# A change to a kernel

A Trainium2 kernel in raw Bass. Each change is traced through the code before it is run; then its result is given, and at the end why.

## The inputs

The reference program's inputs, by name, type and shape:

~~~text
L0_attn_hidden_states: float32 [8, 512, 256]
L0_attn_Wq: float32 [256, 384]
L0_attn_Wk: float32 [256, 384]
L0_attn_Wv: float32 [256, 384]
L0_attn_Wa: float32 [256, 6]
L0_attn_Wb: float32 [256, 6]
L0_attn_Wg: float32 [256, 384]
L0_attn_Wo: float32 [384, 256]
L0_attn_conv_q: float32 [384, 4]
L0_attn_conv_k: float32 [384, 4]
L0_attn_conv_v: float32 [384, 4]
L0_attn_rms_w: float32 [64]
L0_ffn_centroids: float32 [16, 256]
L0_ffn_gate_bias: float32 [16]
L0_ffn_wg_s: float32 [256, 256]
L0_ffn_wu_s: float32 [256, 256]
L0_ffn_wd_s: float32 [256, 256]
L0_ffn_wg: float32 [16, 256, 128]
L0_ffn_wu: float32 [16, 256, 128]
L0_ffn_wd: float32 [16, 128, 256]
L1_attn_W_K: float32 [16, 128, 256]
L1_attn_W_Q: float32 [16, 128, 256]
L1_attn_W_V: float32 [16, 128, 256]
L1_attn_W_O: float32 [256, 2048]
L1_ffn_lut: float32 [16]
L1_ffn_gate_idx: int32 [688, 256]
L1_ffn_up_idx: int32 [688, 256]
L1_ffn_down_idx: int32 [256, 688]
~~~

## The kernel

This version passes the check below. Parts that the changes do not touch are left out, as marked.

~~~python
from contextlib import ExitStack
import math
import numpy as np
import concourse.bass as bass
from concourse import mybir
ALU = mybir.AluOpType
ACT = mybir.ActivationFunctionType
F32 = mybir.dt.float32
F32R = mybir.dt.float32r
BF16 = mybir.dt.bfloat16
I32 = mybir.dt.int32
AX_X = mybir.AxisListType.X
P = 128
NB, T, D = 8, 512, 256
NT = T // P
KD = D // P
HEADS0, PAIRS = 6, 32
HALF = HEADS0 * PAIRS // 2
TAPS = 4
EPS = 1e-5
NEXP, NSHARED = 16, 2
# ... lines 22 to 27 stand in the diff
INTER_PAD = -(-INTER // P) * P
NM = INTER_PAD // P
LUTN = 16
FW = KD * INTER_PAD * 2 + NM * D
LC = FW // NB
# ... lines 33 to 36 left out
PI_MAX = 3.1415925
RSQRT_SEED = float(0x5F3759DF)
START = 1
# ... lines 40 to 53 stand in the diff
        causal = sb("causal", [P, P], BF16)
        half_pi = sb("half_pi", [P, 1])
        fws = sb("fws", [P, FW])
        xin = sb("xin", [P, NT, D])
        xr = sb("xr", [P, NT, D])
        xn = sb("xn", [P, NT, D])
# ... lines 60 to 96 left out
        mask = sb1("mask", [P, NT, NE])
        sg = [sb1(f"sg{i}", [P, T]) for i in range(2)]
        act = [sb1(f"act{i}", [P, T]) for i in range(2)]
        stage1.close()
        def split(name, shape):
# ... lines 102 to 113 stand in the diff
        negmax = sb("negmax", [P, NT])
        rsum = sb("rsum", [P, NT])
        rinv = sb("rinv", [P, NT])
        fsg = [sb(f"fsg{i}", [P, T]) for i in range(2)]
        ft = [sb(f"ft{i}", [P, T]) for i in range(2)]
        fa2 = split("fa2", [P, NM, T])
        def ffn_weights(part):
            w = fw2[part]
            return (w[:, 0:KD * INTER_PAD].rearrange("p (k n) -> p k n", k=KD),
                    w[:, KD * INTER_PAD:2 * KD * INTER_PAD].rearrange("p (k n) -> p k n", k=KD),
                    w[:, 2 * KD * INTER_PAD:].rearrange("p (m n) -> p m n", m=NM))
        s_const = sem("consts_loaded")
        s_made = sem("consts_made")
# ... lines 127 to 132 stand in the diff
        s_x1free = sem("x_taken_stage2")
        s_st1 = sem("x1_stored")
        s_st2 = sem("out_stored")
        s_kept1 = sem("residual_stored_stage1")
        s_xn = [sem(f"ln{n}_normalised") for n in range(4)]
        s_hTp = [sem(f"ln{n}_transposed") for n in range(4)]
        s_hTa = [sem(f"ln{n}_copied_by_scalar") for n in range(4)]
        s_hTv = [sem(f"ln{n}_copied_by_vector") for n in range(4)]
        s_lnc = [sem(f"ln{n}_chain") for n in range(4)]
        s_xdone = [sem(f"sublayer{n}_added") for n in range(4)]
# ... lines 143 to 167 left out
        s_up = sem("expert_up_product")
        s_silu = sem("expert_silu")
        s_act = sem("expert_activation")
        s_dn = sem("expert_down_product")
# ... lines 172 to 184 stand in the diff
        s_kl = sem("k_split")
        s_vh = sem("v_high")
        s_vl = sem("v_split")
# ... lines 188 to 196 left out
        s_o = sem("out_product_bank")
        s_ob = sem("out_product_added")
# ... lines 199 to 201 left out
        s_fg = sem("ffn_gate_product")
        s_fu = sem("ffn_up_product")
# ... lines 204 to 210 left out
        def rows(ap):
            return ap.rearrange("(n p) d -> p n d", p=P)
# ... lines 213 to 219 left out
        def prob_at(j):
            return ((0, 0), (1, 0), (2, 0), (1, 3 * P))[j]
        @block.sync
        def _(sp):
            for dst, src in ((w0s, w0), (wabs, wab), (cws, cw), (invfs, invf), (rmsws, rmsw), (wo0s, wo0),
# ... lines 225 to 230 stand in the diff
                sp.wait_ge(s_up, b * NE + START)
                for p in range(2):
                    sp.dma_start(wgu[p][:], wexp[p][:, 0:2 * D]).then_inc(s_w[p], 16)
                sp.wait_ge(s_dn, b * NE + START)
                for p in range(2):
                    sp.dma_start(wdn[p][:], wexp[p][:, 2 * D:]).then_inc(s_wd[p], 16)
                with sp.Fori(1, NE // 2) as i:
                    for p in range(2):
                        w = wexp[bass.ds(2 * i + p, 1), :, :].rearrange("a p n -> (a p) n")
                        sp.wait_ge(s_up, b * NE + 2 * i + p - 1 + START)
                        sp.dma_start(wgu[p][:], w[:, 0:2 * D]).then_inc(s_w[p], 16)
# ... lines 242 to 255 stand in the diff
                pool.sem_inc(s, START)
            pool.memset(ident[:], 0.0).then_inc(s_made, 1)
            pool.memset(ident_bf[:], 0.0).then_inc(s_made, 1)
# ... lines 259 to 271 left out
                               pattern=[[PAIRS, 3]], channel_multiplier=-1).then_inc(s_made2, 1)
            with pool.Fori(0, NB) as b:
                pool.wait_ge(s_acc, (b + 1) * NE + START)
# ... lines 275 to 300 stand in the diff
            sc.wait_ge(s_made2, 5)
            def layer_norm_copy(n, b):
                sc.wait_ge(s_hTp[n], b + 1)
                sc.activation(hT[:, 0, :], bank[0][:], ACT.Copy).then_inc(s_hTa[n], 1)
            with sc.Fori(0, NB) as b:
                layer_norm_copy(0, b)
                for hf in range(2):
                    for j, dst in enumerate((al, be, ge, go)):
                        sc.wait_ge(s_pa, b * 8 + hf * 4 + j + 1)
                        if j < 2:
                            sc.activation(dst[:, hf, :], bank[4 + j][0:HALF, :], ACT.Tanh, scale=0.5).then_inc(s_ga, 1)
                        else:
                            sc.activation(dst[:, hf, :], bank[4 + j][0:HALF, :], ACT.Silu).then_inc(s_ga, 1)
# ... lines 314 to 329 left out
                sc.activation(aff[:], bia[:], ACT.Exp, scale=-1.0).then_inc(s_ex, 1)
                for e in (0, 1):
                    sc.wait_ge(s_gu, b * NE + e + 1)
                    sc.activation(sg[e][:], bank[e][:], ACT.Silu).then_inc(s_silu, 1)
                with sc.Fori(2, NE, 2) as e:
                    for p in range(2):
                        sc.wait_ge(s_gu, b * NE + e + (p + 1))
                        sc.wait_ge(s_act, b * NE + e + (p - 1))
# ... lines 338 to 365 stand in the diff
                        for i in tiles:
                            ins = sc.activation(pr[:, i, 0:(i + 1) * P], score(i), ACT.Exp, bias=negmax[:, i:i + 1],
                                                accum_out=rsum[:, i:i + 1])
                    ins.then_inc(s_e, 1)
                def high_probs(g):
                    for n in range(3):
                        sc.wait_ge(s_t, 3 * g + n + 1)
                        high(p2[0][:, n, 0:PROB_COLS[n]], bank[2 + n][:, 0:PROB_COLS[n]], s_ph)
# ... lines 374 to 406 stand in the diff
                        sc.wait_ge(s_fm, b * NM + m - 1)
                    sc.activation(fsg[m % 2][:], bank[m % 2][:], ACT.Silu).then_inc(s_fs, 1)
                silu(0)
                for m in range(NM):
                    if m + 1 < NM:
# ... lines 412 to 424 stand in the diff
            v.memset(fws[:], 0.0)
            for k in range(KD):
                for j in range(2):
# ... lines 428 to 439 left out
            def layer_norm(n, b, src):
                done = [0]
                def link(ins):
                    done[0] += 1
                    ins.then_inc(s_lnc[n], 1)
                    v.wait_ge(s_lnc[n], b * LN_LINKS + done[0])
                for i in range(NT):
                    ins = v.bn_stats(stats[:, i, :], src[:, i, :])
                link(ins)
                v.tensor_tensor(mv[:, :, 0], stats[:, :, 1], stats[:, :, 4], ALU.add)
                v.tensor_tensor(rt[:, 0:NT], stats[:, :, 1], stats[:, :, 4], ALU.subtract)
                link(v.tensor_tensor(mv[:, :, 1], stats[:, :, 2], stats[:, :, 5], ALU.add))
                v.tensor_scalar(mv[:, :, 0], mv[:, :, 0], 0.5, None, ALU.mult)
                v.tensor_scalar(mv[:, :, 1], mv[:, :, 1], 1.0 / D, EPS, ALU.mult, ALU.add)
                link(v.tensor_tensor(rt[:, 0:NT], rt[:, 0:NT], rt[:, 0:NT], ALU.mult))
# ... lines 455 to 460 stand in the diff
                ins.then_inc(s_xn[n], 1)
# ... lines 462 to 471 stand in the diff
                    v.tensor_tensor(at(parts[1]), src, high_, ALU.subtract).then_inc(done, 1)
                else:
                    v.scalar_tensor_tensor(at(parts[1]), src, scale, high_, ALU.mult, ALU.subtract).then_inc(done, 1)
            with v.Fori(0, NB) as b:
                v.wait_ge(s_x0, (b + 1) * 16)
                layer_norm(0, b, xin)
                done = [0]
                def link(ins):
                    done[0] += 1
                    ins.then_inc(s_l0, 1)
                    v.wait_ge(s_l0, b * L0_LINKS + done[0])
                def conv_tile(n, dst, hf, quant, first):
                    v.wait_ge(s_pv, b * 8 + n + 1)
                    src = bank[n % 4][0:HALF, :]
# ... lines 486 to 498 left out
                for hf in range(2):
                    conv_tile(4 * hf + 0, ang, hf, 0, True)
                    conv_tile(4 * hf + 1, ang, hf, 1, False)
                    a, n_ = ang[:, hf, :], turns[:, hf, :]
# ... lines 503 to 509 left out
                for hf in range(2):
# ... lines 511 to 522 left out
                    v.tensor_tensor_scan(oo[h], al[h], t3[h], 0.0, ALU.mult, ALU.add).then_inc(s_scan, 1)
# ... lines 524 to 543 left out
                v.wait_ge(s_kept1, b + START)
# ... lines 545 to 547 left out
                ins.then_inc(s_x0free, 1)
                v.wait_ge(s_x0free, b + 1 + START)
# ... lines 550 to 562 left out
                for turn in range(2):
# ... lines 564 to 569 left out
                    dst = pick if turn == 0 else r2
# ... lines 571 to 585 left out
                def activate(g, p):
                    v.wait_ge(s_silu, g + 1)
                    v.wait_ge(s_up, g + 1 + START)
                    v.tensor_tensor(act[p][:], sg[p][:], bank[2 + p][:], ALU.mult).then_inc(s_act, 1)
                def accumulate(g, e, p):
                    v.wait_ge(s_dn, g + 1 + START)
                    v.wait_ge(s_acc, g + START)
# ... lines 593 to 595 left out
                    ins.then_inc(s_acc, 1)
                def lut_step(g, e):
                    v.tensor_scalar(ftmp[:], fidxs[:, bass.ds(b * LC, LC)], lutks[:, bass.ds(e, 1)],
                                    luts[:, bass.ds(e, 1)], ALU.is_equal, ALU.mult).then_inc(s_lut, 1)
                    v.wait_ge(s_lut, 2 * g + 1 + START)
                    v.tensor_tensor(fws[:, bass.ds(b * LC, LC)], fws[:, bass.ds(b * LC, LC)], ftmp[:],
                                    ALU.add).then_inc(s_lut, 1)
                activate(b * NE, 0)
                with v.Fori(0, NE - 2, 2) as e:
                    for p in range(2):
                        g = b * NE + e + p
                        v.wait_ge(s_lut, 2 * g + START)
# ... lines 608 to 610 left out
                activate(b * NE + NE - 1, 1)
                accumulate(b * NE + NE - 2, NE - 2, 0)
                accumulate(b * NE + NE - 1, NE - 1, 1)
# ... lines 614 to 636 stand in the diff
                        for i in tiles:
                            ins = v.tensor_reduce(negmax[:, i:i + 1], score(i), AX_X, ALU.max, negate=True)
                        ins.then_inc(s_mx, 1)
                def low_probs(g):
                    for n in range(3):
                        v.wait_ge(s_ph, 3 * g + n + 1)
                        low(p2, bank[2 + n][:, 0:PROB_COLS[n]], s_pl, lambda part: part[:, n, 0:PROB_COLS[n]])
                def low_z(g):
                    v.wait_ge(s_zh, g + 1)
                    low(z2, bank[0][:], s_zl)
                def invert_sums(g):
                    v.wait_ge(s_ob, g + START)
# ... lines 649 to 654 stand in the diff
                        for i in (2 * n, 2 * n + 1):
# ... lines 656 to 663 stand in the diff
                    if not last:
# ... lines 665 to 683 stand in the diff
                    if m >= 2:
                        v.wait_ge(s_fa, b * NM + m - 1)
                    v.tensor_tensor(ft[m % 2][:], fsg[m % 2][:], bank[2 + m % 2][:], ALU.mult).then_inc(s_fm, 1)
                def ffn_low(m):
                    v.wait_ge(s_fh, b * NM + m + 1)
                    low(fa2, ft[m % 2][:], s_fa, lambda part: part[:, m, :])
# ... lines 690 to 692 left out
                        ffn_product(m + 1)
                    ffn_low(m)
# ... lines 695 to 715 stand in the diff
            def project(dst, w):
                for k in range(KD):
                    ins = mm(dst, w(k), hT[:, k, :], start=(k == 0), stop=(k == KD - 1))
                return ins
            with pe.Fori(0, NB) as b:
                layer_norm_transpose(0, b)
                for hf in range(2):
# ... lines 723 to 728 left out
                    for kind, j, w in plan:
                        if hf == 1:
                            pe.wait_ge(s_cv if kind == "v" else s_ga, b * 8 + j + 1)
                        dst = bank[j if kind == "v" else 4 + j][0:HALF, :]
                        project(dst, w).then_inc(s_pv if kind == "v" else s_pa, 1)
                pe.wait_ge(s_cv, b * 8 + 8)
                for hf in range(2):
                    pe.wait_ge(s_sq, b * 2 + hf + 1)
                    for i in range(NT):
                        dst = bank[2][:, i * HEADS0 + 3 * hf:i * HEADS0 + 3 * hf + 3]
# ... lines 739 to 749 left out
                for i in range(NT):
                    dst = bank[6 + i // 2][:, (i % 2) * D:(i % 2 + 1) * D]
# ... lines 752 to 764 left out
                def gate_up(g, p, nload):
                    pe.wait_ge(s_w[p], nload * 16)
# ... lines 767 to 769 left out
                    project(bank[2 + p][:], lambda k: wgu[p][:, D + k * P:D + (k + 1) * P]).then_inc(s_up, 1)
                def gate_up_first(g, p, nload):
                    pe.wait_ge(s_w[p], nload * 16)
                    pe.wait_ge(s_lgc, b + 1)
                    project(bank[p][:], lambda k: wgu[p][:, k * P:(k + 1) * P]).then_inc(s_gu, 1)
                    project(bank[2 + p][:], lambda k: wgu[p][:, D + k * P:D + (k + 1) * P]).then_inc(s_up, 1)
                def down(g, p, nload):
                    pe.wait_ge(s_wd[p], nload * 16)
# ... lines 778 to 781 left out
                    ins.then_inc(s_dn, 1)
# ... lines 783 to 785 left out
                with pe.Fori(0, NE // 2 - 1) as i:
                    for p in (1, 0):
                        g = b * NE + 2 * i + (2 - p)
                        gate_up(g + 1, 1 - p, b * (NE // 2) + i + 2)
                        pe.wait_ge(s_acc, g - 1 + START)
                        down(g, p, b * (NE // 2) + i + (1 if p else 2))
                pe.wait_ge(s_acc, b * NE + NE - 2 + START)
                down(b * NE + NE - 1, 1, b * (NE // 2) + NE // 2)
            def mm3(dst, w, x, start, stop):
                mm(dst, w[0], x[0], start=start, stop=False)
                mm(dst, w[0], x[1], start=False, stop=False)
# ... lines 797 to 819 stand in the diff
                    for tiles in SCORE_BANKS:
                        for i in tiles:
                            dst = score(i)
                            mm3(dst, parts(q2, lambda t: t[:, i * P:(i + 1) * P]),
                                parts(k2, lambda t: t[:, 0:(i + 1) * P]), True, False)
                            ins = mm(dst[:, i * P:(i + 1) * P], ident_bf[:], causal[:], start=False, stop=True)
                        ins.then_inc(s_s, 1)
                def transpose_probs(g):
                    pe.wait_ge(s_e, g + 1)
                    for tiles in PROB_TILES:
                        for j in tiles:
                            n, c = prob_at(j)
                            for i in range(j, NT):
# ... lines 833 to 896 stand in the diff
_OUT = (NB, T, D)
def kernel(**inputs):
    import concourse.bacc as bacc
    from concourse.bass_utils import run_bass_kernel_spmd
    a = {k: np.asarray(v) for k, v in inputs.items()}
# ... lines 902 to 905 left out
    wq, wk, wv, wg = (a["L0_attn_W" + c] for c in "qkvg")
    w0 = np.stack([halves(wq, 0), halves(wk, 0), halves(wv, 0), halves(wv, 1), halves(wg, 0), halves(wg, 1)], 1)
    w0 = kt(w0.reshape(D, -1)).reshape(P, KD, 6, 2, HALF)
    wab = kt(np.concatenate([a["L0_attn_Wa"], a["L0_attn_Wb"]], 1)).reshape(P, KD, 2, HEADS0)
    cq, ck, cv = (a["L0_attn_conv_" + c].T for c in "qkv")
    cw = np.stack([halves(cq, 0), halves(ck, 0), halves(cv, 0), halves(cv, 1)])
    cw = cw.transpose(3, 0, 2, 1)
    invf = np.tile((1.0 / 10000.0 ** (np.arange(0, 64, 2, dtype=np.float32) / np.float32(64))).astype(np.float32), 3)
    rw = np.tile(a["L0_attn_rms_w"].reshape(PAIRS, 2), (3, 1))
    wo0 = a["L0_attn_Wo"].reshape(2, HALF, 2, D).transpose(1, 0, 2, 3)
    cent = kt(a["L0_ffn_centroids"].T)
    gb = np.tile(a["L0_ffn_gate_bias"], (P, NT, 1))
    gate = np.concatenate([a["L0_ffn_wg"], a["L0_ffn_wg_s"].reshape(D, NSHARED, P).transpose(1, 0, 2)])
    up = np.concatenate([a["L0_ffn_wu"], a["L0_ffn_wu_s"].reshape(D, NSHARED, P).transpose(1, 0, 2)])
    down = np.concatenate([a["L0_ffn_wd"], a["L0_ffn_wd_s"].reshape(NSHARED, P, D)])
    def ekt(w):
        return w.reshape(NE, KD, P, P).transpose(0, 2, 1, 3).reshape(NE, P, D)
# ... lines 923 to 931 stand in the diff
    fidx = np.concatenate([kt(padded(gi).T).reshape(P, -1), kt(padded(ui).T).reshape(P, -1),
                           padded(di.T).reshape(NM, P, D).transpose(1, 0, 2).reshape(P, -1)], 1)
# ... lines 934 to 940 stand in the diff
        arr = np.ascontiguousarray(arr)
        arrays[f"in_{name}"] = arr
        args.append(nc.dram_tensor(f"in_{name}", arr.shape, mybir.dt.from_np(arr.dtype), kind="ExternalInput").ap())
    args.append(nc.dram_tensor("out_x", _OUT, F32, kind="ExternalOutput").ap())
    two_layer_program(nc, *args)
    r = run_bass_kernel_spmd(nc, [arrays], core_ids=[0])
    return r.results[0]["out_x"]
~~~

## The check

Each version is built for the chip and then run in the instruction-level simulator with its race detector on. The run must end, and the outputs must be finite and agree with the reference within bounds. A version can fail by a data race, a semaphore race, a deadlock, NaN or inf, wrong values, a read of memory that it has not written, or a refusal by the build. The simulator fills memory that was never written with NaN and refuses most reads of bytes that still belong to an earlier tile.

## Change 1, to the kernel above

~~~diff
--- before.py
+++ after.py
@@ -22,6 +22,8 @@
 NE = NEXP + NSHARED
 SHARED_RATIO = 0.1
 NH, DH = 16, 128
+NPAIR = NH // 2
+QUADS = NH // 4 - 1
 SCALE = 1.0 / math.sqrt(DH)
 NEG = -1e10
 INTER = 688
@@ -40,14 +42,14 @@
 LN_LINKS = 14
 L0_LINKS = 50
 RC_LINKS = 19
-def two_layer_program(nc, x_in, w0, wab, cw, invf, rmsw, wo0, cent, gbias, wexp, iota16, lutk, wqkvo, fidx, lut, out):
+def two_layer_program(nc, x_in, w0, wab, cw, invf, rmsw, wo0, cent, gbias, wexp, iota16, lutk, wpair, fidx, lut, out):
     ctx = ExitStack()
     with ctx:
         def sb(name, shape, dt=F32):
             return ctx.enter_context(nc.sbuf_tensor(name, shape, dt))
         def sem(name):
             return ctx.enter_context(nc.semaphore(name))
-        x1 = nc.dram_tensor("x1_between_stages", [NB, T, D], F32, kind="Internal").ap()
+        x1 = nc.dram_tensor("x1_between_stages", [NB + 1, T, D], F32, kind="Internal").ap()
         bank = [ctx.enter_context(nc.psum_tensor(f"bank{i}", [P, 512], F32)) for i in range(8)]
         ident = sb("ident", [P, P])
         ident_bf = sb("ident_bf", [P, P], BF16)
@@ -102,12 +104,15 @@
             return [sb(f"{name}_{part}", shape, F32R) for part in ("high", "low")]
         fw2 = split("fw2", [P, FW])
         h2 = split("h2", [P, KD, T])
-        wraw = [sb(f"wraw{i}", [P, 4 * D]) for i in range(2)]
-        wqkv2 = [split(f"wqkv{i}", [P, 3, KD, DH]) for i in range(2)]
+        f2 = split("f2", [P, KD, T])
+        wraw = [sb(f"wraw{i}", [P, 6 * D]) for i in range(2)]
+        wraw_o = [sb(f"wraw_o{i}", [P, 2, D]) for i in range(2)]
+        wqk2 = [split(f"wqk{i}", [P, 2, KD, DH]) for i in range(2)]
+        wv2 = [split(f"wv{i}", [P, KD, 2 * DH]) for i in range(2)]
         wo2 = [split(f"wo{i}", [P, D]) for i in range(2)]
         q2 = split("q2", [P, T])
         k2 = split("k2", [P, T])
-        v2 = [split(f"v2{i}", [P, NT, DH]) for i in range(2)]
+        v2 = [split(f"v2{i}", [P, NT, 2, DH]) for i in range(2)]
         pr = sb("pr", [P, NT, T])
         p2 = split("p2", [P, 3, T])
         z2 = split("z2", [P, T])
@@ -127,6 +132,7 @@
         s_made2 = sem("consts_selected")
         s_setup = sem("setup_by_vector")
         s_set = sem("setup_chain")
+        s_pad = sem("extra_batch_stored")
         s_x0 = sem("x_loaded_stage1")
         s_x0free = sem("x_taken_stage1")
         s_x1 = sem("x_loaded_stage2")
@@ -172,13 +178,17 @@
         s_acc = sem("expert_added")
         s_lut = sem("lut_chain")
         s_wr = [sem(f"head_weights_loaded{i}") for i in range(2)]
-        s_wqh = sem("head_qkv_weights_high")
+        s_wro = [sem(f"out_weights_loaded{i}") for i in range(2)]
+        s_wrv = [sem(f"v_weights_loaded{i}") for i in range(2)]
+        s_wqh = sem("head_qk_weights_high")
+        s_wvh = sem("pair_v_weights_high")
+        s_wv = sem("pair_v_weights_split")
         s_woh = sem("head_out_weights_high")
-        s_wq = sem("head_qkv_weights_split")
+        s_wq = sem("head_qk_weights_split")
         s_wo = sem("head_out_weights_split")
         s_q = sem("q_product")
         s_k = sem("k_product")
-        s_v = sem("v_product")
+        s_v = sem("v_half_product")
         s_qh = sem("q_high")
         s_ql = sem("q_split")
         s_kh = sem("k_high")
@@ -225,6 +235,7 @@
                              (cents, cent), (gbiass, gbias), (iotas, iota16), (lutks, lutk), (luts, lut),
                              (fidxs, fidx)):
                 sp.dma_start(dst[:], src).then_inc(s_const, 16)
+            sp.dma_start(x1[NB, :, :], x_in[0, :, :]).then_inc(s_pad, 16)
             with sp.Fori(0, NB) as b:
                 sp.wait_ge(s_x0free, b + START)
                 sp.dma_start(xin[:], rows(x_in[bass.ds(b, 1), :, :].rearrange("a t d -> (a t) d"))).then_inc(s_x0, 16)
@@ -242,14 +253,34 @@
                         sp.wait_ge(s_dn, b * NE + 2 * i + p - 1 + START)
                         sp.dma_start(wdn[p][:], w[:, 2 * D:]).then_inc(s_wd[p], 16)
             sp.wait_ge(s_st1, 16 * NB)
+            sp.wait_ge(s_pad, 16)
+            sp.wait_ge(s_lut, 2 * NB * NE + START)
+            def pair_weights(p, w):
+                return ((s_wr[p], wraw[p][:, 0:4 * D], w[:, 0:4 * D]),
+                        (s_wrv[p], wraw[p][:, 4 * D:6 * D], w[:, 4 * D:6 * D]),
+                        (s_wro[p], wraw_o[p][:].rearrange("p h d -> p (h d)"), w[:, 6 * D:]))
+            def reload_pair(n, p, w):
+                qk, v_, o = pair_weights(p, w)
+                sp.wait_ge(s_wq, 2 * n - 2)
+                sp.dma_start(qk[1], qk[2]).then_inc(qk[0], 16)
+                sp.wait_ge(s_wv, n - 1)
+                sp.dma_start(v_[1], v_[2]).then_inc(v_[0], 16)
+                sp.wait_ge(s_wo, 2 * n - 2)
+                sp.dma_start(o[1], o[2]).then_inc(o[0], 16)
+            sp.dma_start(xin[:], rows(x1[0, :, :])).then_inc(s_x1, 16)
+            for p in range(2):
+                for loaded, dst, src in pair_weights(p, wpair[p]):
+                    sp.dma_start(dst, src).then_inc(loaded, 16)
             with sp.Fori(0, NB) as b:
-                sp.wait_ge(s_x1free, b + START)
-                sp.dma_start(xin[:], rows(x1[bass.ds(b, 1), :, :].rearrange("a t d -> (a t) d"))).then_inc(s_x1, 16)
-                with sp.Fori(0, NH // 2) as i:
+                next_x = rows(x1[bass.ds(b + 1, 1), :, :].rearrange("a t d -> (a t) d"))
+                sp.wait_ge(s_x1free, b + 1)
+                sp.dma_start(xin[:], next_x).then_inc(s_x1, 16)
+                with sp.Fori(1, NPAIR // 2) as i:
                     for p in range(2):
-                        sp.wait_ge(s_wo, b * NH + 2 * i + p - 1 + 2 * START)
-                        sp.dma_start(wraw[p][:], wqkvo[bass.ds(2 * i + p, 1), :, :].rearrange("a p n -> (a p) n")
-                                     ).then_inc(s_wr[p], 16)
+                        reload_pair(b * NPAIR + 2 * i + p, p,
+                                    wpair[bass.ds(2 * i + p, 1), :, :].rearrange("a p n -> (a p) n"))
+                for p in range(2):
+                    reload_pair(b * NPAIR + (NPAIR + p), p, wpair[p])
         @block.gpsimd
         def _(pool):
             for s in (s_kept1,):
@@ -275,26 +306,31 @@
                 pool.dma_start(rows(x1[bass.ds(b, 1), :, :].rearrange("a t d -> (a t) d")), xr[:]).then_inc(s_st1, 16)
                 pool.wait_ge(s_st1, b * 16 + 16)
                 pool.sem_inc(s_kept1, 1)
-            pool.sem_inc(s_wo, 2 * START)
             pool.wait_ge(s_lut, 2 * NB * NE + START)
-            with pool.Fori(0, NB) as b:
-                def low_qkv(g, p):
-                    high, low = (w[:].rearrange("p c k n -> p (c k n)") for w in wqkv2[p])
-                    pool.wait_ge(s_wqh, g + 1)
-                    pool.tensor_tensor(low, wraw[p][:, 0:3 * D], high.bitcast(F32), ALU.subtract).then_inc(s_wq, 1)
-                def low_o(g, p):
-                    pool.wait_ge(s_woh, g + 1)
-                    pool.tensor_tensor(wo2[p][1][:], wraw[p][:, 3 * D:4 * D], wo2[p][0][:].bitcast(F32), ALU.subtract
-                                       ).then_inc(s_wo, 1)
-                low_qkv(b * NH, 0)
-                low_qkv(b * NH + 1, 1)
-                low_o(b * NH, 0)
-                with pool.Fori(0, NH // 2 - 1) as i:
-                    for p in range(2):
-                        g = b * NH + 2 * i + p
-                        low_o(g + 1, 1 - p)
-                        low_qkv(g + 2, p)
-                low_o(b * NH + NH - 1, 1)
+            def low_qk_weights(g, e, r):
+                high, low = (w[:].rearrange("p c k n -> p (c k n)") for w in wqk2[e])
+                pool.wait_ge(s_wqh, g + 1)
+                pool.tensor_tensor(low, wraw[r][:, 2 * e * D:2 * (e + 1) * D], high.bitcast(F32), ALU.subtract
+                                   ).then_inc(s_wq, 1)
+            def low_v_weights(n, r):
+                high, low = (w[:].rearrange("p k n -> p (k n)") for w in wv2[r])
+                pool.wait_ge(s_wvh, n + 1)
+                pool.tensor_tensor(low, wraw[r][:, 4 * D:6 * D], high.bitcast(F32), ALU.subtract).then_inc(s_wv, 1)
+            def low_out_weights(g, e, r):
+                pool.wait_ge(s_woh, g + 1)
+                pool.tensor_tensor(wo2[e][1][:], wraw_o[r][:, e, :], wo2[e][0][:].bitcast(F32), ALU.subtract
+                                   ).then_inc(s_wo, 1)
+            low_qk_weights(0, 0, 0)
+            low_qk_weights(1, 1, 0)
+            low_v_weights(0, 0)
+            low_v_weights(1, 1)
+            low_out_weights(0, 0, 0)
+            with pool.Fori(0, NB * NH // 4) as i:
+                for j in range(4):
+                    low_out_weights(4 * i + (j + 1), (j + 1) % 2, (j + 1) // 2 % 2)
+                    low_qk_weights(4 * i + (j + 2), j % 2, (j + 2) // 2 % 2)
+                    if j % 2:
+                        low_v_weights(2 * i + (j // 2 + 2), j // 2 % 2)
         @block.scalar
         def _(sc):
             sc.sem_inc(s_st2, 16)
@@ -338,28 +374,44 @@
                         sc.activation(sg[p][:], bank[p][:], ACT.Silu).then_inc(s_silu, 1)
             def high(dst, src, done, scale=1.0):
                 sc.activation(dst, src, ACT.Copy, scale=scale).then_inc(done, 1)
-            def layer_norm_high(n, b):
+            def layer_norm_high(n, b, dst, bank0):
                 sc.wait_ge(s_hTp[n], b + 1)
                 for k in range(KD):
-                    high(h2[0][:, k, :], bank[k][:], s_hTa[n])
+                    high(dst[0][:, k, :], bank[bank0 + k][:], s_hTa[n])
+            def high_qk(g):
+                sc.wait_ge(s_q, g + 1)
+                high(q2[0][:], bank[0][:], s_qh, SCALE)
+                sc.wait_ge(s_k, g + 1 + 2 * START)
+                high(k2[0][:], bank[1][:], s_kh)
+            def high_v(c, r, half, src):
+                sc.wait_ge(s_v, c + 1 + 3 * START)
+                high(v2[r][0][:, 2 * half:2 * half + 2].rearrange("p t h n -> p (t h n)"), src, s_vh)
+            def high_qk_weights(g, e, r, nload):
+                sc.wait_ge(s_wr[r], nload * 16)
+                sc.wait_ge(s_k, g - 1 + 2 * START)
+                high(wqk2[e][0][:].rearrange("p c k n -> p (c k n)"), wraw[r][:, 2 * e * D:2 * (e + 1) * D], s_wqh)
+            def high_v_weights(n, r, nload):
+                sc.wait_ge(s_wrv[r], nload * 16)
+                sc.wait_ge(s_v, 2 * n - 2 + 3 * START)
+                high(wv2[r][0][:].rearrange("p k n -> p (k n)"), wraw[r][:, 4 * D:6 * D], s_wvh)
+            def high_out_weights(g, e, r, nload):
+                sc.wait_ge(s_wro[r], nload * 16)
+                sc.wait_ge(s_o, 2 * g - 2 + 3 * START)
+                high(wo2[e][0][:], wraw_o[r][:, e, :], s_woh)
+            def open_batch(b):
+                layer_norm_high(2, b, h2, 0)
+                high_qk(b * NH)
+                high_v(b * NH, 0, 0, bank[5][:])
+                high_v(b * NH + 1, 0, 1, bank[2][:])
             sc.wait_ge(s_lut, 2 * NB * NE + START)
+            high_qk_weights(0, 0, 0, 1)
+            high_qk_weights(1, 1, 0, 1)
+            high_v_weights(0, 0, 1)
+            high_v_weights(1, 1, 1)
+            high_out_weights(0, 0, 0, 1)
+            open_batch(0)
             high(fw2[0][:], fws[:], s_fwh)
             with sc.Fori(0, NB) as b:
-                def high_qk(g):
-                    sc.wait_ge(s_q, g + 1)
-                    high(q2[0][:], bank[0][:], s_qh, SCALE)
-                    sc.wait_ge(s_k, g + 1)
-                    high(k2[0][:], bank[1][:], s_kh)
-                def high_v(g, p):
-                    sc.wait_ge(s_v, g + 1 + 2 * START)
-                    high(v2[p][0][:].rearrange("p t n -> p (t n)"), bank[5][:], s_vh)
-                def high_wqkv(g, p, nload):
-                    sc.wait_ge(s_wr[p], nload * 16)
-                    sc.wait_ge(s_v, g - 1 + 2 * START)
-                    high(wqkv2[p][0][:].rearrange("p c k n -> p (c k n)"), wraw[p][:, 0:3 * D], s_wqh)
-                def high_wo(g, p):
-                    sc.wait_ge(s_o, 2 * g - 2 + 3 * START)
-                    high(wo2[p][0][:], wraw[p][:, 3 * D:4 * D], s_woh)
                 def softmax(g):
                     for n, tiles in enumerate(SCORE_BANKS):
                         sc.wait_ge(s_mx, 3 * g + n + 1)
@@ -374,33 +426,31 @@
                 def high_z(g):
                     sc.wait_ge(s_z, g + 1)
                     high(z2[0][:], bank[0][:], s_zh)
-                high_wqkv(b * NH, 0, b * (NH // 2) + 1)
-                high_wqkv(b * NH + 1, 1, b * (NH // 2) + 1)
-                high_wo(b * NH, 0)
-                layer_norm_high(2, b)
-                high_qk(b * NH)
-                high_v(b * NH, 0)
-                with sc.Fori(0, NH // 2 - 1) as i:
-                    for p in range(2):
-                        g = b * NH + 2 * i + p
-                        softmax(g)
+                def head(i, j, last_pair=False, last=False):
+                    g = b * NH + (4 * i + j)
+                    def nload(pairs_on):
+                        return b * (NPAIR // 2) + (i + (pairs_on // 2 + 1))
+                    softmax(g)
+                    if not last:
                         high_qk(g + 1)
-                        high_wo(g + 1, 1 - p)
-                        high_probs(g)
-                        high_v(g + 1, 1 - p)
-                        high_wqkv(g + 2, p, b * (NH // 2) + i + 2)
-                        high_z(g)
-                g = b * NH + NH - 2
-                softmax(g)
-                high_qk(g + 1)
-                high_wo(g + 1, 1)
-                high_probs(g)
-                high_v(g + 1, 1)
-                high_z(g)
-                softmax(g + 1)
-                high_probs(g + 1)
-                high_z(g + 1)
-                layer_norm_high(3, b)
+                    on = (j + 1) // 2
+                    high_out_weights(g + 1, (j + 1) % 2, on % 2, nload(on))
+                    high_probs(g)
+                    if not last_pair:
+                        high_v(g + 2, (j // 2 + 1) % 2, j % 2, bank[5][:])
+                    on = (j + 2) // 2
+                    high_qk_weights(g + 2, j % 2, on % 2, nload(on))
+                    if j % 2:
+                        on = j // 2 + 2
+                        high_v_weights(b * NPAIR + (2 * i + on), on % 2, nload(on))
+                    high_z(g)
+                with sc.Fori(0, QUADS) as i:
+                    for j in range(4):
+                        head(i, j)
+                for j in range(4):
+                    head(QUADS, j, last_pair=j >= 2, last=j == 3)
+                open_batch(b + 1)
+                layer_norm_high(3, b, f2, 3)
                 def silu(m):
                     sc.wait_ge(s_fg, b * NM + m + 1)
                     if m >= 2:
@@ -412,13 +462,13 @@
                         silu(m + 1)
                     sc.wait_ge(s_fm, b * NM + m + 1)
                     high(fa2[0][:, m, :], ft[m % 2][:], s_fh)
-                sc.wait_ge(s_xdone[3], b + 1)
+                sc.wait_ge(s_xdone[3], b + 1 + START)
                 sc.dma_start(rows(out[bass.ds(b, 1), :, :].rearrange("a t d -> (a t) d")), xr[:]).then_inc(s_st2, 16)
             sc.wait_ge(s_st2, 16 * NB + 16)
         @block.vector
         def _(ve_):
             v = ve_
-            for s in (s_x0free, s_x1free, s_acc, s_lut, s_ob):
+            for s in (s_x0free, s_acc, s_lut, s_ob, s_xdone[3]):
                 v.sem_inc(s, START)
             v.wait_ge(s_const, 16 * CONST_DMAS)
             v.memset(mask[:], SHARED_RATIO).then_inc(s_setup, 1)
@@ -455,6 +505,8 @@
                 link(v.scalar_tensor_tensor(va[:, 0:NT], rt[:, 0:NT], 0.25, mv[:, :, 1], ALU.mult, ALU.add))
                 rsqrt(NT, link, 0)
                 assert done[0] == LN_LINKS
+                if n == 3:
+                    v.wait_ge(s_hTp[2], b + 2)
                 for i in range(NT):
                     ins = v.tensor_scalar(xn[:, i, :], src[:, i, :], mv[:, i, 0:1], ry[:, i:i + 1],
                                           ALU.subtract, ALU.mult)
@@ -462,10 +514,10 @@
                 if n < 2:
                     v.wait_ge(s_hTp[n], b + 1)
                     v.tensor_copy(hT[:, 1, :], bank[1][:]).then_inc(s_hTv[n], 1)
-                else:
-                    for k in range(KD):
-                        v.wait_ge(s_hTa[n], b * KD + k + 1)
-                        low(h2, bank[k][:], s_hTv[n], lambda part: part[:, k, :])
+            def layer_norm_low(n, b, dst, bank0):
+                for k in range(KD):
+                    v.wait_ge(s_hTa[n], b * KD + k + 1)
+                    low(dst, bank[bank0 + k][:], s_hTv[n], lambda part: part[:, k, :])
             def low(parts, src, done, at=lambda part: part[:], scale=None):
                 high_ = at(parts[0]).bitcast(F32)
                 if scale is None:
@@ -614,23 +666,26 @@
                 for e in (NE - 2, NE - 1):
                     v.wait_ge(s_lut, 2 * (b * NE + e) + START)
                     lut_step(b * NE + e, e)
+            def low_qk(g):
+                v.wait_ge(s_qh, g + 1)
+                low(q2, bank[0][:], s_ql, scale=SCALE)
+                v.wait_ge(s_kh, g + 1)
+                low(k2, bank[1][:], s_kl)
+            def low_v(c, r, half, src):
+                v.wait_ge(s_vh, c + 1)
+                low(v2[r], src, s_vl, lambda part: part[:, 2 * half:2 * half + 2].rearrange("p t h n -> p (t h n)"))
+            def open_batch(b):
+                low_qk(b * NH)
+                low_v(b * NH, 0, 0, bank[5][:])
+                low_v(b * NH + 1, 0, 1, bank[2][:])
             v.wait_ge(s_lut, 2 * NB * NE + START)
+            v.wait_ge(s_x1, 16)
+            layer_norm(2, 0, xin)
+            layer_norm_low(2, 0, h2, 0)
+            open_batch(0)
             v.wait_ge(s_fwh, 1)
             low(fw2, fws[:], s_fw)
             with v.Fori(0, NB) as b:
-                v.wait_ge(s_x1, (b + 1) * 16)
-                layer_norm(2, b, xin)
-                v.wait_ge(s_st2, b * 16 + 16)
-                v.tensor_copy(xr[:], xin[:]).then_inc(s_x1free, 1)
-                v.wait_ge(s_x1free, b + 1 + START)
-                def low_qk(g):
-                    v.wait_ge(s_qh, g + 1)
-                    low(q2, bank[0][:], s_ql, scale=SCALE)
-                    v.wait_ge(s_kh, g + 1)
-                    low(k2, bank[1][:], s_kl)
-                def low_v(g, p):
-                    v.wait_ge(s_vh, g + 1)
-                    low(v2[p], bank[5][:], s_vl, lambda part: part[:].rearrange("p t n -> p (t n)"))
                 def score_max(g):
                     for n, tiles in enumerate(SCORE_BANKS):
                         v.wait_ge(s_s, 3 * g + n + 1)
@@ -649,6 +704,7 @@
                     v.reciprocal(rinv[:], rsum[:]).then_inc(s_ri, 1)
                 def add_out(g):
                     v.wait_ge(s_ri, g + 1)
+                    v.wait_ge(s_x1free, b + 1)
                     v.wait_ge(s_ob, g + START)
                     for n in range(2):
                         v.wait_ge(s_o, 2 * g + n + 1 + 3 * START)
@@ -656,8 +712,8 @@
                             ins = v.scalar_tensor_tensor(xr[:, i, :], bank[6 + n][:, (i % 2) * D:(i % 2 + 1) * D],
                                                          rinv[:, i:i + 1], xr[:, i, :], ALU.mult, ALU.add)
                     ins.then_inc(s_ob, 1)
-                def head(h, p, first=False, last=False):
-                    g = b * NH + h
+                def head(i, j, first=False, last_pair=False, last=False):
+                    g = b * NH + (4 * i + j)
                     score_max(g)
                     if not first:
                         add_out(g - 1)
@@ -665,19 +721,26 @@
                         low_qk(g + 1)
                     low_probs(g)
                     invert_sums(g)
-                    if not last:
-                        low_v(g + 1, 1 - p)
+                    if not last_pair:
+                        low_v(g + 2, (j // 2 + 1) % 2, j % 2, bank[5][:])
                     low_z(g)
-                low_qk(b * NH)
-                low_v(b * NH, 0)
                 head(0, 0, first=True)
-                with v.Fori(0, NH // 2 - 1) as i:
-                    for p in (1, 0):
-                        head(2 * i + (2 - p), p)
-                head(NH - 1, 1, last=True)
+                v.wait_ge(s_st2, b * 16 + 16)
+                v.tensor_copy(xr[:], xin[:]).then_inc(s_x1free, 1)
+                with v.Fori(0, QUADS) as i:
+                    for j in (1, 2, 3, 4):
+                        head(i + j // 4, j % 4)
+                head(QUADS, 1)
+                v.wait_ge(s_x1, (b + 2) * 16)
+                layer_norm(2, b + 1, xin)
+                head(QUADS, 2, last_pair=True)
+                head(QUADS, 3, last_pair=True, last=True)
                 add_out(b * NH + NH - 1)
+                layer_norm_low(2, b + 1, h2, 0)
                 v.wait_ge(s_ob, b * NH + NH + START)
                 layer_norm(3, b, xr)
+                open_batch(b + 1)
+                layer_norm_low(3, b, f2, 3)
                 def ffn_product(m):
                     v.wait_ge(s_fs, b * NM + m + 1)
                     v.wait_ge(s_fu, b * NM + m + 1)
@@ -695,21 +758,22 @@
                 v.wait_ge(s_fd, b + 1)
                 for i in range(2):
                     x2 = xr[:, 2 * i:2 * i + 2, :].rearrange("p n d -> p (n d)")
-                    ins = v.tensor_tensor(x2, bank[4 + i][:], x2, ALU.add)
+                    ins = v.tensor_tensor(x2, bank[6 + i][:], x2, ALU.add)
                 ins.then_inc(s_xdone[3], 1)
         @block.tensor
         def _(pe):
             mm = pe.matmul
-            for s, n in ((s_dn, 1), (s_up, 1), (s_o, 3), (s_v, 2)):
+            for s, n in ((s_dn, 1), (s_up, 1), (s_o, 3), (s_v, 3), (s_k, 2)):
                 pe.sem_inc(s, n * START)
             pe.wait_ge(s_const, 16 * CONST_DMAS)
             pe.wait_ge(s_made2, 5)
             pe.wait_ge(s_setup, 2)
-            def layer_norm_transpose(n, b):
+            def layer_norm_transpose(n, b, bank0=0):
                 pe.wait_ge(s_xn[n], b + 1)
                 for k in range(KD):
                     for i in range(NT):
-                        ins = pe.transpose(bank[k][:, i * P:(i + 1) * P], xn[:, i, k * P:(k + 1) * P], ident[:])
+                        ins = pe.transpose(bank[bank0 + k][:, i * P:(i + 1) * P], xn[:, i, k * P:(k + 1) * P],
+                                           ident[:])
                 ins.then_inc(s_hTp[n], 1)
                 pe.wait_ge(s_hTa[n], (b + 1) * (1 if n < 2 else KD))
                 pe.wait_ge(s_hTv[n], (b + 1) * (1 if n < 2 else KD))
@@ -797,23 +861,35 @@
                 return mm(dst, w[1], x[0], start=False, stop=stop)
             def parts(pair, at):
                 return [at(t) for t in pair]
-            def project3(dst, w_at):
+            def project3(dst, w_at, x):
                 for k in range(KD):
-                    ins = mm3(dst, [w_at(part, k) for part in range(2)], parts(h2, lambda t: t[:, k, :]),
+                    ins = mm3(dst, [w_at(part, k) for part in range(2)], parts(x, lambda t: t[:, k, :]),
                               k == 0, k == KD - 1)
                 return ins
+            def make_qk(g, e):
+                pe.wait_ge(s_wq, g + 1)
+                project3(bank[0][:], lambda part, k: wqk2[e][part][:, 0, k, :], h2).then_inc(s_q, 1)
+                project3(bank[1][:], lambda part, k: wqk2[e][part][:, 1, k, :], h2).then_inc(s_k, 1)
+            def make_v(n, r, half, dst):
+                pe.wait_ge(s_wv, n + 1)
+                for i in range(2):
+                    for k in range(KD):
+                        at = (2 * half + i) * P
+                        ins = mm3(dst[:, 2 * i * DH:2 * (i + 1) * DH], parts(h2, lambda t: t[:, k, at:at + P]),
+                                  parts(wv2[r], lambda t: t[:, k, :]), k == 0, k == KD - 1)
+                ins.then_inc(s_v, 1)
+            def open_batch(b):
+                layer_norm_transpose(2, b)
+                make_qk(b * NH, 0)
+                pe.wait_ge(s_vl, b * NH)
+                make_v(b * NPAIR, 0, 0, bank[5])
+                make_v(b * NPAIR, 0, 1, bank[2])
+            layer_norm_transpose(2, 0)
+            make_qk(0, 0)
+            make_v(0, 0, 0, bank[5])
+            make_v(0, 0, 1, bank[2])
+            pe.wait_ge(s_vl, 2)
             with pe.Fori(0, NB) as b:
-                layer_norm_transpose(2, b)
-                def make_qk(g, p):
-                    pe.wait_ge(s_wq, g + 1)
-                    project3(bank[0][:], lambda part, k: wqkv2[p][part][:, 0, k, :]).then_inc(s_q, 1)
-                    project3(bank[1][:], lambda part, k: wqkv2[p][part][:, 1, k, :]).then_inc(s_k, 1)
-                def make_v(g, p):
-                    for i in range(NT):
-                        for k in range(KD):
-                            ins = mm3(bank[5][:, i * P:(i + 1) * P], parts(h2, lambda t: t[:, k, i * P:(i + 1) * P]),
-                                      parts(wqkv2[p], lambda t: t[:, 2, k, :]), k == 0, k == KD - 1)
-                    ins.then_inc(s_v, 1)
                 def scores(g):
                     pe.wait_ge(s_ql, g + 1)
                     pe.wait_ge(s_kl, g + 1)
@@ -833,64 +909,73 @@
                                 at = c + (i - j) * P
                                 ins = pe.transpose(bank[2 + n][:, at:at + P], pr[:, i, j * P:(j + 1) * P], ident[:])
                         ins.then_inc(s_t, 1)
-                def make_z(g, p):
+                def make_z(g, i, j):
+                    pe.wait_ge(s_vl, b * NH + (4 * i + (2 * (j // 2) + 2)))
                     done = 0
                     for n, tiles in enumerate(PROB_TILES):
                         pe.wait_ge(s_pl, 3 * g + n + 1)
-                        for j in tiles:
-                            n_, c = prob_at(j)
+                        for t_ in tiles:
+                            n_, c = prob_at(t_)
                             done += 1
-                            ins = mm3(bank[0][:, j * P:T], parts(v2[p], lambda t: t[:, j, :]),
-                                      parts(p2, lambda t: t[:, n_, c:c + T - j * P]), done == 1, done == NT)
+                            ins = mm3(bank[0][:, t_ * P:T], parts(v2[j // 2 % 2], lambda t: t[:, t_, j % 2, :]),
+                                      parts(p2, lambda t: t[:, n_, c:c + T - t_ * P]), done == 1, done == NT)
                     ins.then_inc(s_z, 1)
-                def project_out(g, p):
-                    pe.wait_ge(s_wo, g + 1 + 2 * START)
+                def project_out(g, e):
+                    pe.wait_ge(s_wo, g + 1)
                     pe.wait_ge(s_zl, g + 1)
                     pe.wait_ge(s_ob, g + START)
                     for n in range(2):
                         for i in (2 * n, 2 * n + 1):
                             ins = mm3(bank[6 + n][:, (i % 2) * D:(i % 2 + 1) * D],
-                                      parts(z2, lambda t: t[:, i * P:(i + 1) * P]), parts(wo2[p], lambda t: t[:]),
+                                      parts(z2, lambda t: t[:, i * P:(i + 1) * P]), parts(wo2[e], lambda t: t[:]),
                                       True, True)
                         ins.then_inc(s_o, 1)
-                def head(h, p, first=False, last=False):
-                    g = b * NH + h
+                def head(i, j, first=False, last_pair=False, last=False):
+                    g = b * NH + (4 * i + j)
                     if not first:
-                        project_out(g - 1, 1 - p)
+                        project_out(g - 1, (j + 1) % 2)
                     if not last:
-                        make_qk(g + 1, 1 - p)
+                        make_qk(g + 1, (j + 1) % 2)
                     transpose_probs(g)
+                    if not last_pair:
+                        pe.wait_ge(s_vl, g + 2)
+                        make_v(b * NPAIR + (2 * i + (j // 2 + 1)), (j // 2 + 1) % 2, j % 2, bank[5])
+                    if first:
+                        pe.wait_ge(s_xdone[3], b + START)
                     if not last:
-                        pe.wait_ge(s_vl, g + 1)
-                        make_v(g + 1, 1 - p)
                         pe.wait_ge(s_ql, g + 2)
-                    make_z(g, p)
+                    make_z(g, i, j)
                     if not last:
                         scores(g + 1)
-                make_qk(b * NH, 0)
-                make_v(b * NH, 0)
                 scores(b * NH)
                 head(0, 0, first=True)
-                with pe.Fori(0, NH // 2 - 1) as i:
-                    for p in (1, 0):
-                        head(2 * i + (2 - p), p)
-                head(NH - 1, 1, last=True)
+                with pe.Fori(0, QUADS) as i:
+                    for j in (1, 2, 3, 4):
+                        head(i + j // 4, j % 4)
+                head(QUADS, 1)
+                head(QUADS, 2, last_pair=True)
+                head(QUADS, 3, last_pair=True, last=True)
                 project_out(b * NH + NH - 1, 1)
-                layer_norm_transpose(3, b)
+                open_batch(b + 1)
+                layer_norm_transpose(3, b, 3)
                 pe.wait_ge(s_fw, 1)
+                pe.wait_ge(s_ql, b * NH + NH + 1)
+                pe.wait_ge(s_kl, b * NH + NH + 1)
+                pe.wait_ge(s_vl, b * NH + NH + 2)
                 gate, up, down = zip(ffn_weights(0), ffn_weights(1))
                 for m in range(NM):
                     m0 = m * P
                     if m >= 2:
                         pe.wait_ge(s_fs, b * NM + m - 1)
-                    project3(bank[m % 2][:], lambda part, k: gate[part][:, k, m0:m0 + P]).then_inc(s_fg, 1)
+                    project3(bank[m % 2][:], lambda part, k: gate[part][:, k, m0:m0 + P], f2).then_inc(s_fg, 1)
                     if m >= 2:
                         pe.wait_ge(s_fm, b * NM + m - 1)
-                    project3(bank[2 + m % 2][:], lambda part, k: up[part][:, k, m0:m0 + P]).then_inc(s_fu, 1)
+                    project3(bank[2 + m % 2][:], lambda part, k: up[part][:, k, m0:m0 + P], f2).then_inc(s_fu, 1)
                 pe.wait_ge(s_fa, b * NM + NM)
+                pe.wait_ge(s_ob, b * NH + NH + START)
                 for i in range(NT):
                     for m in range(NM):
-                        ins = mm3(bank[4 + i // 2][:, (i % 2) * D:(i % 2 + 1) * D],
+                        ins = mm3(bank[6 + i // 2][:, (i % 2) * D:(i % 2 + 1) * D],
                                   parts(fa2, lambda t: t[:, m, i * P:(i + 1) * P]), [w[:, m, :] for w in down],
                                   m == 0, m == NM - 1)
                 ins.then_inc(s_fd, 1)
@@ -923,9 +1008,11 @@
     wexp = np.concatenate([ekt(gate), ekt(up), down], 2)
     iota = np.tile(np.arange(NEXP, dtype=np.float32), (P, NT, 1))
     lutk = np.tile(np.arange(NE, dtype=np.float32), (P, 1))
-    qkv = np.stack([a["L1_attn_W_Q"], a["L1_attn_W_K"], a["L1_attn_W_V"]], 1)
-    qkv = qkv.reshape(NH, 3, DH, KD, P).transpose(0, 4, 1, 3, 2).reshape(NH, P, -1)
-    wqkvo = np.concatenate([qkv, a["L1_attn_W_O"].reshape(D, NH, DH).transpose(1, 2, 0)], 2)
+    wq1, wk1, wv1 = (a["L1_attn_W_" + c] for c in "QKV")
+    qk = np.stack([wq1, wk1], 1).reshape(NPAIR, 2, 2, DH, KD, P).transpose(0, 5, 1, 2, 4, 3).reshape(NPAIR, P, -1)
+    vw = wv1.reshape(NPAIR, 2, DH, KD, P).transpose(0, 4, 3, 1, 2).reshape(NPAIR, P, -1)
+    ow = a["L1_attn_W_O"].reshape(D, NPAIR, 2, DH).transpose(1, 3, 2, 0).reshape(NPAIR, P, -1)
+    wpair = np.concatenate([qk, vw, ow], 2)
     gi, ui, di = (a[f"L1_ffn_{n}_idx"] for n in ("gate", "up", "down"))
     def padded(idx):
         return np.concatenate([idx, np.full((INTER_PAD - INTER, D), LUTN, idx.dtype)])
@@ -934,7 +1021,7 @@
     lut = np.zeros((P, NE), np.float32)
     lut[:, :LUTN] = a["L1_ffn_lut"]
     named = dict(x=a["L0_attn_hidden_states"], w0=w0, wab=wab, cw=cw, invf=invf[:, None], rmsw=rw, wo0=wo0, cent=cent,
-                 gbias=gb, wexp=wexp, iota=iota, lutk=lutk, wqkvo=wqkvo, fidx=fidx, lut=lut)
+                 gbias=gb, wexp=wexp, iota=iota, lutk=lutk, wpair=wpair, fidx=fidx, lut=lut)
     nc = bacc.Bacc("TRN2", target_bir_lowering=False, num_devices=1)
     arrays, args = {}, []
     for name, arr in named.items():
~~~

### Trace

1. Hunks in order.
 - Constants `NPAIR`=8, `QUADS`=3; `wqkvo` becomes `wpair`; DRAM `x1` gains row NB.
 - Buffers: new `f2`, `wraw_o`, `wqk2`, `wv2`; `wraw` and `v2` widen.
 - Semaphores: new `s_pad`, `s_wro`, `s_wrv`, `s_wvh`, `s_wv`.
 - Sync: pad row, preloads, `reload_pair`.
 - GpSimd: low weight parts in one flat loop of 32 quads.
 - Scalar: `open_batch`, `head(i, j)`, `f2` from banks 3 and 4, `s_xdone[3]` with START.
 - Vector: layer norm 2 for b+1 between heads 13 and 14; `xr` copy after head 0.
 - Tensor: V per pair into banks 5 and 2, `open_batch(b + 1)` before layer norm 3, FFN down in banks 6 and 7.
 - Host: `wpair` layout.

2. Space. Printed large stage 2 buffers, bytes per partition: `fws` 18432, `fw2` 36864, `h2` and `f2` 16384, `wraw` 12288, `wraw_o` 4096, `wqk2` 8192, `wv2` 8192, `wo2` 4096, `q2`, `k2`, `z2` 12288, `v2` 16384, `pr` 8192, `p2` 12288, `fsg` and `ft` 8192, `fa2` 24576, `xin`/`xr`/`xn` 12288. The sum is 202752. The Trainium skill's SBUF page gives about 208 KiB, 212992, usable. About 10 KB remains for small constants, some in left-out lines; no printed line exceeds it.

3. Host layout. `qk` becomes (pair, p, head, q/k, kd, dh): head e starts at 2·e·D with 512 columns, matching `wraw[r][:, 2 * e * D:2 * (e + 1) * D]`. `vw` is (pair, p, kd, head, dh), 512 columns at 4D, matching `wv2`'s [KD, 2·DH]. `ow` is (pair, dh, head, D), matching `wraw_o[:, e, :]`. Each V matmul writes 256 columns, tokens by (head, dh), as `part[:, 2 * half:2 * half + 2]` expects. The two groups in a bank run one after the other, so the second start clearing the bits harms nothing.

4. Does a reload overwrite weights still being split? Pair n replaces n-2, whose heads are 2n-4 and 2n-3; both low parts done gives `s_wq` 2n-2, as waited. V waits n-1 and out waits 2n-2. The low subtraction itself waits for the high copy, so both readers are covered.

5. Load counts. `nload(on)` is 4b+i+on//2+1. Pair 8b+2i+on in slot on%2 has load number (8b+2i+on)//2+1, the same. At b=0, i=0, j=1, V pair 2 needs load 2 of slot 0. At b=7, i=3, j=3, V pair 65 needs load 33 of slot 1: initial load plus four in each of eight batches, 33.

6. Could sync sit behind something a consumer needs? At head 4i+1, pair 2i+2's V follows pair 2i+1's out load, which waits `s_wo` 4i; head 4i-1's out split is requested at head 4i-2. At head 4i+3, pair 2i+3's V follows pair 2i+2's out load, waiting `s_wo` 4i+2, requested at head 4i. In batch b the reloads also follow `s_x1free >= b+1`, signalled after head 0; the earliest need for pair 8b+2 is head 1. GpSimd's order (out g+1, qk g+2, V on odd j) equals Scalar's. No cycle.

7. Reuse of split weights. `wqk2[e]` for g waits `s_k` g-1+2, head g-2's product. `wv2` for n waits `s_v` 2n-2+3, both halves of n-2. `wo2` waits `s_o` 2g-2+3, head g-2. START totals in the Tensor block are 3, 3 and 2, consistent with each.

8. V numbering. Head g=16b+4i+j makes half j%2 of pair 8b+2i+j//2+1, index g+2; `high_v(g + 2...)` and `low_v(g + 2...)` agree. Bank 5 is rewritten after `s_vl >= g+2`, index g+1 taken. Can `v2` be overwritten under `make_z`? At j=0 the target slot was last read by head g-1's `make_z`, issued earlier on TensorE; the Trainium skill's TensorE page says matmuls complete in program order, and `high_v` waits for the later `s_v`. `make_z` at j=0 or 1 waits 16b+4i+2, at j=2 or 3 waits 16b+4i+4: both halves.

9. Batch hand-over on PSUM. Before `open_batch(b + 1)`, `project_out` waits `s_zl` for bank 0; bank 1 was released by `s_kl` in head 15's scores; bank 2 by `s_pl`; bank 5 by `s_vl >= 16(b+1)`. Layer norm 3 uses banks 3 and 4, whose probabilities were taken, and waits for both copies. FFN gate enters banks 0 and 1 after `s_ql`/`s_kl` 16b+17, and up enters bank 2 after `s_vl` 16b+18. Down enters 6 and 7 after `s_ob`. Next batch's first write to 6 and 7 is in head 1, after head 0's `s_xdone[3] >= b+1`. Scores after the FFN follow `s_fa`, which follows the reads of banks 2 and 3.

10. Does the last trip wait for a batch that does not exist? At b=7 Vector waits `s_x1 >= 144`: one initial load plus eight is nine. Row 8 comes from `sp.dma_start(x1[NB, :, :], x_in[0, :, :])`, waited through `s_pad`, finite. Tensor wants `s_xn[2] >= 9`, `s_wq >= 129` and `s_wv >= 65`; GpSimd gives 130 and 66. All met.

11. `xn`, `xin`, `xr`. Layer norm 2 rewrites `xn` after layer norm 3's copies of the previous batch were waited on by `layer_norm_low(3...)`. Layer norm 3 rewrites it after `s_hTp[2] >= b+2`, nine at b=7. `xin` reloads only after `s_x1free >= b+1`. The `xr` copy waits `s_st2` 16b+16, batch b-1's store, and `add_out` waits for the copy.

12. End-of-batch order across engines: Tensor transposes 2, Scalar and Vector copy; Vector runs layer norm 3 while Tensor makes Q, K and V, which need only Scalar and GpSimd weights; then `open_batch` lows, then `f2`. Each engine's `s_hTa`/`s_hTv` values match. `h2` is overwritten only after transposes that follow head 15's products; `f2` after the previous FFN likewise. Scalar's `s_xdone[3] >= b+2` is batch b's addition past START.

13. First entry. Sync's `s_lut` wait protects the reused stage 1 space before `wraw` is written. The first `s_vl >= 2` clears bank 2 before scores. Unread loads at the end (pair 65's qk and out) have no reader.

14. Forecast: no fault survives. The riskiest new access is V's second half in bank 2, beside scores and FFN up; `pe.wait_ge(s_vl, 2)` and `pe.wait_ge(s_vl, b * NH + NH + 2)` close it. Residual doubt lies in hidden constants' space. A pass is expected.

Verdict before the run: it passes the check (chance of passing: 82 in 100).

### Result

The version failed with a semaphore race.

~~~text
SemaphoreRace: The program ends on core 0 but no engine of the core is ordered after these semaphore increments. Wait for each on core 0 before the program ends (a plain Pool drain also waits for Pool's own DMAs):
  semaphore $173 out_weights_loaded1: SP (I-242) (incremented it to 528)
~~~

## Trying a fix

Semaphore $173, `out_weights_loaded1`, is `s_wro[1]`. Sync loads slot 1 once before the loop, then in each batch three times in `sp.Fori(1, NPAIR // 2)` and once after it: 1 + 8 * 4 = 33 loads, 33 * 16 = 528. The last is pair 65. At b=7, i=3, j=3, Scalar's `high_out_weights` takes head 128, which is pair 64 in slot 0, so its slot 1 waits stop at 32 loads, 512. The trailing `reload_pair` calls set this off. Pair 65's `s_wr[1]` load has no wait of its own either; only its V load is awaited, by `s_wrv[1]`. Having no reader does not settle an issued DMA. An engine must wait for 528 on both semaphores; the end of Sync's block does so without delaying any consumer.

~~~diff
--- before.py
+++ after.py
@@ -282,4 +282,6 @@
                 for p in range(2):
                     reload_pair(b * NPAIR + (NPAIR + p), p, wpair[p])
+            for s in (s_wr[1], s_wro[1]):
+                sp.wait_ge(s, 16 * (NB * NPAIR // 2 + 1))
         @block.gpsimd
         def _(pool):
~~~

The new waits ask for 16 * (8 * 8 // 2 + 1) = 528, exactly the final count of each semaphore, so they can be met and put Sync after both unread loads. They follow Sync's last DMA and hold nothing back, and they use no space. Slot 0's final qk and out loads and both V loads already have waits in Scalar. The remaining risk is a value mismatch that the end-of-program report hid. Chance of passing: 91 in 100.

The patched version passed the check.

The run confirms that waits for 528 on `s_wr[1]` and `s_wro[1]` clear the report, and that no value mismatch lay behind it; the patched version was not run on a chip. The patch cures the fault with real waits. Both unread loads are still issued. The message named `s_wro[1]` alone, so the `s_wr[1]` wait is not proven necessary, and the sentence above that an engine must wait for 528 on both semaphores was too strict. The likely reason, inferred and not run, is that Sync issues pair 65's V load after its qk load and Scalar waits for 528 on `s_wrv[1]`. The Trainium skill's DMA page says that a semaphore increment lands only after every earlier write from the same DMA engine, and both loads span 128 partitions and so use all 16 engines. Pair 65's out load is issued after that V load, so nothing orders its increments.

## Why change 1 failed

The rule that decides the case comes from the message: each DMA's increment of a semaphore must be ordered before the program ends, also where nobody reads the data that it announces. The printed wait on `s_st2` at the end orders only the stores.

Before the change, Sync loaded exactly the NB · NH heads, and `sc.wait_ge(s_wr[p], nload * 16)` reached the last load of each slot. The output does not depend on `wraw_o[1]` after the last head. Whether a chip would suffer from a DMA that outlives the program was not run.

The trace in hindsight. Step 13 went wrong. It met the place, "Unread loads at the end (pair 65's qk and out) have no reader", and closed it as harmless, assuming that data nobody reads needs no wait. A DMA still increments its semaphore, and the check covers semaphores as well as memory.

Step 5 had the count in hand: 33 loads per slot. At the last head it tested the top value only for V, where on = 3 reaches slot 1. The same `nload(on)` at j=3 gives on = 2, slot 0, for qk and out, so the top value of slot 1 needed its own test for each of those two semaphores.

Step 14's "no fault survives" was false for the same reason. It placed the remaining doubt in space, although step 2's sum recounts correctly to 202752 bytes. Step 10's counts for `s_x1`, `s_wq` and `s_wv` also hold, but they only show that waits are met, not that every increment is waited for.

To carry over. When a change prefetches past the last trip, compare for each DMA semaphore and slot the final increment with the largest value any engine waits for. Where the increment is larger, some engine must still be ordered after it before the program ends, by a wait for it or for something that comes after it, or, for Pool's own DMAs, by a plain Pool drain, even if nobody reads the data.
